# A change to a kernel

A Trainium2 kernel in raw Bass. Each change is traced through the code before it is run; then its result is given, and at the end why.

## The inputs

From the reference program:

~~~python
kernel_name = 'mk_conv_seq_d2_conv_nchw384_r2_5b8438'
~~~

The reference program's inputs, by name, type and shape:

~~~text
x: float32 [16, 192, 56, 56]
L0_conv_pw_w: float32 [192, 192]
L0_conv_pw_g: float32 [192]
L0_conv_pw_b: float32 [192]
L0_conv_pw_m: float32 [192]
L0_conv_pw_v: float32 [192]
L0_conv_dwk_w: float32 [192, 1, 13, 13]
L0_conv_dwk_g: float32 [192]
L0_conv_dwk_b: float32 [192]
L0_conv_dwk_m: float32 [192]
L0_conv_dwk_v: float32 [192]
L0_conv_dw1_w: float32 [192]
L0_conv_dw1_g: float32 [192]
L0_conv_dw1_b: float32 [192]
L0_conv_dw1_m: float32 [192]
L0_conv_dw1_v: float32 [192]
L1_conv_ln1_g: float32 [192]
L1_conv_ln1_b: float32 [192]
L1_conv_ln2_g: float32 [192]
L1_conv_ln2_b: float32 [192]
L1_conv_gamma1: float32 [192]
L1_conv_gamma2: float32 [192]
L1_conv_att_alpha: float32 [4]
L1_conv_att_w1: float32 [192, 1, 1, 1]
L1_conv_att_w3: float32 [192, 1, 3, 3]
L1_conv_att_w5: float32 [192, 1, 5, 5]
L1_conv_att_wk: float32 [192, 192]
L1_conv_att_wv: float32 [192, 192]
L1_conv_att_wr: float32 [192, 192]
L1_conv_att_wo: float32 [192, 192]
L1_conv_sp_decay: float32 [2, 192]
L1_conv_sp_first: float32 [2, 192]
L1_conv_ffn_alpha: float32 [4]
L1_conv_ffn_w1: float32 [192, 1, 1, 1]
L1_conv_ffn_w3: float32 [192, 1, 3, 3]
L1_conv_ffn_w5: float32 [192, 1, 5, 5]
L1_conv_ffn_wk: float32 [768, 192]
L1_conv_ffn_wv: float32 [192, 768]
L1_conv_ffn_wr: float32 [192, 192]
~~~

## The kernel

This version passes the check below. Parts that the changes do not touch are left out, as marked.

~~~python
from contextlib import ExitStack
import concourse.bass as bass
from concourse import mybir
F32 = mybir.dt.float32
F32R = mybir.dt.float32r
ALU = mybir.AluOpType
ACT = mybir.ActivationFunctionType
AX_X = mybir.AxisListType.X
C = 192
W = 56
HW = W * W
CT = 96
KT = C // CT
HID = 4 * C
HT = HID // 128
G = 8
NG = C // G
PJ = W // 2
K13, K5, K3 = 13, 5, 3
PITCH = 62
PXC = 2 * W
PXP = PITCH + W
JC = 4
NCH = PJ // JC
TC = JC * PXC
NQ = NCH
UNITS = 2 * NQ
ROWS_AT = [3, 5, 6, 8, 9, 11, 12]
RESIDUAL_AT = [5, 7, 8, 10, 11, 12, 13]
RING = 4
QT = HW // NQ
QW = W // NQ
LN_EPS = 1e-5
BN_EPS = 1e-5
NEG = -1e30
VEC = ["pw_v", "dwk_v", "dw1_v", "pw_g", "dwk_g", "dw1_g", "pw_b", "dwk_b", "dw1_b",
       "pw_m", "dwk_m", "dw1_m", "dw1_w", "ln1_g", "ln1_b", "ln2_g", "ln2_b", "gamma1", "gamma2",
       "dec0", "dec1", "first0", "first1"]
NV = len(VEC)
V = {n: i for i, n in enumerate(VEC)}
def band(k):
    dmax = (k // 2 + 1) // 2
    centre = 2 * PITCH * dmax + PXP - 1
    return dmax, centre, 2 * centre + 2, 2 * PITCH * 2 * dmax + PXP
def free(ap, pattern, offset=0):
    return bass.AP(ap.tensor, ap.offset + offset, [list(ap.ap[0])] + pattern)
def dram(t, offset, pattern):
    return bass.AP(t.tensor, offset, pattern)
def taps_view(ap, k, centre):
    return free(ap, [[PITCH, k], [1, k]], centre - (k // 2) * (PITCH + 1))
def rounded(ap):
    return ap.bitcast(F32R)
def split_matmul(pe, bank, w, x, start, stop):
    (w_hi, w_lo), (x_hi, x_lo) = ([rounded(p) for p in t] for t in (w, x))
    pe.matmul(bank, w_hi, x_hi, start=start, stop=False)
    pe.matmul(bank, w_hi, x_lo, start=False, stop=False)
    return pe.matmul(bank, w_lo, x_hi, start=False, stop=stop)
class Mem:
    def __init__(self, nc, ctx):
        self.nc, self.ctx = nc, ctx
    def sb(self, name, shape, dt=F32):
        return self.ctx.enter_context(self.nc.sbuf_tensor(name, shape, dt))
    def ps(self, name, shape=(128, 512)):
        return self.ctx.enter_context(self.nc.psum_tensor(name, list(shape), F32))
    def sem(self, name):
        return self.ctx.enter_context(self.nc.semaphore(name))
def pair_batch(t, B, b, offset=None):
    row = B * G * PJ
    return dram(t, b * G * PJ if offset is None else offset, [[row, PXC], [PXC * row, NG], [1, G * PJ]])
def pair_group(t, B, g):
    row = B * G * PJ
    return dram(t, g * PXC * row, [[row, PXC], [1, row]])
def copy_pairs(eng, to, of, signal):
    for r in range(2):
        tile, rest = slice(r * PITCH, r * PITCH + W), r * W
        part = []
        for ap in (to, of):
            dims = [list(d) for d in ap.ap]
            if dims[0][1] == PXP:
                part.append(ap[tile])
            else:
                part.append(bass.AP(ap.tensor, ap.offset + rest * dims[0][0], [[dims[0][0], W]] + dims[1:]))
        eng.dma_start(part[0], part[1]).then_inc(signal, 16)
def by_group(t):
    return t[:, :, :].rearrange("p (g c) j -> p g (c j)", g=NG)
def prepare(nc, ins, keep, wpw, shift_pw, f13_d, f5a_d, f5f_d, sa_d, sf_d, bias_d):
    with ExitStack() as ctx:
# ... lines 88 to 114 left out
        step = m.sem("prep_steps")
# ... lines 116 to 145 left out
        def _(dve):
            done = [0]
            def link(ins_):
                done[0] += 1
                ins_.then_inc(step, 1)
                dve.wait_ge(step, done[0])
# ... lines 152 to 157 left out
            dve.scalar_tensor_tensor(uw[:, :, :], rates[:, :, 2:4], 1.0 / HW,
                                     keep.decay[:, :, :], ALU.mult, ALU.add).then_inc(var_ready, 1)
            dve.wait_ge(root, 2)
            link(dve.reciprocal(sd[:, :, :], sd[:, :, :]))
# ... lines 162 to 210 left out
        def _(act):
# ... lines 212 to 214 left out
            act.wait_ge(var_ready, 3)
            act.activation(keep.bonus[:, :, :], uw[:, :, :], ACT.Exp).then_inc(expo, 1)
            act.wait_ge(step, folds[0])
            act.dma_start(f13_d.rearrange("(k p) n -> p k n", p=CT), f13[:, :, :]).then_inc(stored, 16)
# ... lines 219 to 224 left out
def pointwise(nc, B, x, wpw, shift_pw, xpw_d):
    with ExitStack() as ctx:
# ... lines 227 to 229 left out
        NB = 7
# ... lines 231 to 235 left out
        PAIRS = PJ // 2
        block = ctx.enter_context(nc.Block())
        def load(sp, b, u):
            sp.dma_start(xin[u][:, :, :], dram(x, b * C * HW, [[HW, CT], [CT * HW, KT], [1, HW]])
                         ).then_inc(loaded[u], 16)
        @block.sync
        def _(sp):
            load(sp, 0, 0)
            load(sp, 1, 1)
            with sp.Fori(0, B // 2 - 1) as i:
                for u in range(2):
                    sp.wait_ge(ps_ready, (i * 2 + u + 1) * PAIRS)
                    load(sp, i * 2 + (u + 2), u)
# ... lines 249 to 264 left out
        def _(dve):
            dve.sem_inc(ps_free, NB)
            with dve.Fori(0, B // 2) as i:
                for u in range(2):
                    dve.wait_ge(stored[u], i * 16 + 16)
                    for jp in range(PAIRS):
                        dve.wait_ge(ps_ready, i * (2 * PAIRS) + (u * PAIRS + jp + 1))
                        dve.tensor_tensor(
                            xp[u][:, :, 2 * jp:2 * jp + 2],
                            ps[jp % NB][0:PXC, 0:2 * C].rearrange("p (q c) -> p c q", q=2),
                            free(shift_pw[0:PXC, :], [[1, C], [0, 2]]), ALU.add).then_inc(ps_free, 1)
        @block.scalar
        def _(act):
            for u in range(2):
                act.sem_inc(stored[u], 16)
            with act.Fori(0, B // 2) as i:
                for u in range(2):
                    act.wait_ge(ps_free, i * (2 * PAIRS) + ((u + 1) * PAIRS + NB))
                    act.dma_start(pair_batch(xpw_d, B, i * 2 + u),
                                  by_group(xp[u])
                                  ).then_inc(stored[u], 16)
            for u in range(2):
                act.wait_ge(stored[u], 16 * (B // 2 + 1))
def depthwise(nc, B, name, src, parts, k, f_d, dst, bias_d, stats, flipped=False):
    dmax, centre, length, cols = band(k)
    N = B * PJ
    assert N <= 512
    with ExitStack() as ctx:
# ... lines 293 to 298 left out
        SLOTS = 4
# ... lines 300 to 319 left out
        IN = 32
        BASE = 2 * G
        step_in = PITCH if parts == PXP else W
        def channel(i, n):
            group = n // G
            return group % 2, n % G, i * (2 * G) + (n + 1), i + (group // 2 + 1)
        def rest_of_band(eng, i, n):
            u, cc, _, _ = channel(i, n)
            p = [q[0:parts, :] for q in wp[n % SLOTS]]
            eng.wait_ge(rounded_done, i * (4 * G) + (2 * n + 1))
            eng.tensor_tensor(rounded(p[1]), wt[u][0:parts, cc, :], p[0], ALU.subtract).then_inc(band_split, 1)
        @block.sync
        def _(sp):
            def place(g):
                return [g * (PXC * B * G * PJ), g * G, g * (G * length)]
            def load_input(at, u):
                whole = raw[u][:, :, :, :].rearrange("p b c j -> p (b c j)")
                group = dram(src, at[0], [[B * G * PJ, PXC], [1, B * G * PJ]])
                if parts == PXC:
                    sp.dma_start(whole[0:PXC], group).then_inc(in_loaded[u], 16)
                else:
                    copy_pairs(sp, whole, group, in_loaded[u])
            def load_bias(at, u):
                sp.dma_start(col[u][:, 0, :], dram(bias_d, at[1], [[0, PXP], [1, G]])
                             ).then_inc(in_loaded[u], 16)
            def load_bands(at, u):
                for r in range(2):
                    sp.dma_start(wt[u][r * step_in:r * step_in + W, :, :],
                                 dram(f_d, at[2] + PITCH * r, [[1, W], [length, G], [1, cols]])
                                 ).then_inc(w_loaded[u], 16)
            sp.wait_ge(zeroed, 4 if parts == PXP else 2)
            for u in range(2):
                load_input(place(u), u)
# ... lines 353 to 383 left out
        def _(pool):
            with pool.Fori(0, NG // 2) as i:
                for n in range(2 * G):
                    u, cc, _, _ = channel(i, n)
                    rest_of_band(pool, i, n)
                    pool.wait_ge(rounded_done, i * (4 * G) + (2 * n + 2))
                    p = zp[n % SLOTS]
                    pool.tensor_tensor(rounded(p[1][0:parts]), by_pair(z[u][0:parts, :, cc, :]), p[0][0:parts],
                                       ALU.subtract).then_inc(in_split, 1)
        @block.vector
        def _(dve):
# ... lines 395 to 399 left out
            dve.memset(s1[:, :], 0.0).then_inc(summed, 1)
            dve.memset(s2[:, :], 0.0).then_inc(summed, 1)
            dve.sem_inc(out_read, 2)
            by_pixel = lambda t: t[:, :, :, :].rearrange("p b c j -> p b j c")
            with dve.Fori(0, NG // 2) as i:
                for u in range(2):
                    dve.wait_ge(ps_free, i * (2 * G) + (G * (u + 2)))
                    dve.wait_ge(summed, i * 4 + (2 * u + 2))
                    dve.tensor_reduce(part[0][:, :, :], by_pixel(out[u]), AX_X, ALU.add).then_inc(reduced, 1)
                    dve.wait_ge(reduced, i * 4 + (2 * u + 1))
                    dve.tensor_add(s1[:, :], s1[:, :], flat(part[0])).then_inc(summed, 1)
                    dve.tensor_mul(sq[:, :, :, :], out[u][:, :, :, :], out[u][:, :, :, :]).then_inc(out_read, 1)
                    dve.wait_ge(out_read, i * 2 + (u + 3))
                    dve.tensor_reduce(part[1][:, :, :], by_pixel(sq), AX_X, ALU.add).then_inc(reduced, 1)
                    dve.wait_ge(reduced, i * 4 + (2 * u + 2))
                    dve.tensor_add(s2[:, :], s2[:, :], flat(part[1])).then_inc(summed, 1)
        @block.scalar
        def _(act):
# ... lines 418 to 420 left out
            def round_parts(i, n):
                u, cc, number, loads = channel(i, n)
                act.wait_ge(conv_done, i * (2 * G) + (n + 1 + BASE - SLOTS))
                if cc == 0:
                    act.wait_ge(w_loaded[u], loads * 32)
                    act.wait_ge(in_loaded[u], loads * IN)
                act.activation(rounded(wp[n % SLOTS][0][0:parts, :]), wt[u][0:parts, cc, :], ACT.Copy
                               ).then_inc(rounded_done, 1)
                act.activation(rounded(zp[n % SLOTS][0][0:parts]), by_pair(z[u][0:parts, :, cc, :]), ACT.Copy
                               ).then_inc(rounded_done, 1)
            def groups(i, last):
                for n in range(2 * G):
                    u, cc, _, _ = channel(i, n)
                    if n + AHEAD < 2 * G or not last:
                        round_parts(i, n + AHEAD)
                    if cc == 0:
                        act.wait_ge(stored[u], i * 32 + 32)
                        act.wait_ge(out_read, i * 2 + (u + 1))
                    act.wait_ge(conv_done, i * (2 * G) + (BASE + n + 1))
                    o = out[u][:, :, cc, :]
                    p = ps[cc][0:PXP, 0:N].rearrange("p (j b) -> p b j", b=B)
                    act.activation(o, p, ACT.Gelu, bias=col[u][:, 0, cc:cc + 1]).then_inc(ps_free, 1)
                    if cc == G - 1:
                        act.wait_ge(ps_free, i * (2 * G) + (G * (u + 2)))
                        copy_pairs(act, pair_group(dst, B, i * 2 + u),
                                   out[u][:, :, :, :].rearrange("p b c j -> p (b c j)"), stored[u])
            AHEAD = 3
# ... lines 448 to 454 left out
def omni(nc, B, name, src, f_d, s_d, dst, rs, ms):
    dmax, _, length, cols = band(K5)
    N = B * PJ
    assert N <= 512
    with ExitStack() as ctx:
# ... lines 460 to 464 left out
        SLOTS = 4
        wp = [[m.sb(f"{name}_band{s}_part{n}", [PXP, cols]) for n in range(2)] for s in range(SLOTS)]
        zp = [[m.sb(f"{name}_in{s}_part{n}", [PXP, PJ, B]) for n in range(2)] for s in range(SLOTS)]
        NB = 4
# ... lines 469 to 485 left out
        H = G // 2
        BASE = 2 * G
        W_LOADS, IN_LOADS = 48, 32
        flat = lambda t: t[:, :, :].rearrange("p j b -> p (j b)")
        def channel(i, n):
            group = n // G
            return group % 2, n % G, i * (2 * G) + (n + 1), i + (group // 2 + 1)
        @block.sync
        def _(sp):
            def place(g):
                return [g * (PXC * B * G * PJ), g * (G * length), g * (G * cols)]
            def load_input(at, u):
                whole = raw[u][:, :, :, :].rearrange("p b c j -> p (b c j)")
                group = dram(src, at[0], [[B * G * PJ, PXC], [1, B * G * PJ]])
                copy_pairs(sp, whole, group, in_loaded[u])
            def load_bands(at, u):
                for r in range(2):
                    sp.dma_start(wt[u][r * PITCH:r * PITCH + W, :, :],
                                 dram(f_d, at[1] + PITCH * r, [[1, W], [length, G], [1, cols]])
                                 ).then_inc(w_loaded[u], 16)
                sp.dma_start(wt[u][W:W + 1, :, :], dram(s_d, at[2], [[G * cols, 1], [cols, G], [1, cols]])
                             ).then_inc(w_loaded[u], 16)
# ... lines 508 to 537 left out
        def _(pool):
            with pool.Fori(0, NG // 2) as i:
                for n in range(2 * G):
                    u, cc, number, _ = channel(i, n)
                    pool.wait_ge(in_high, number)
                    p = zp[n % SLOTS]
                    pool.tensor_tensor(rounded(p[1][:, :, :]), z[u][:, cc], p[0][:, :, :], ALU.subtract
                                       ).then_inc(in_split, 1)
# ... lines 546 to 555 left out
            def scale(i, g, half):
                u, _, number, loads = channel(i, g * G)
                part = slice(half * H, (half + 1) * H)
                if half == 0:
                    dve.wait_ge(in_loaded[u], loads * IN_LOADS)
                    dve.wait_ge(conv_done, number + (G - 1))
                dve.tensor_mul(by_image(z[u][:, part]), raw[u][:, :, part, :], free(rs_ps, [[PJ, B], [0, H], [1, PJ]])
                               ).then_inc(scaled, 1)
            def centre_(i, g, half):
                v = z[g % 2][:, half * H:(half + 1) * H].rearrange("p c j b -> p c (j b)")
                dve.wait_ge(scaled, i * 4 + (2 * g + half + 1))
                dve.tensor_sub(v, v, free(ms_ps, [[0, H], [1, N]])).then_inc(centred, 1)
            def rest_of_band(i, n):
                u, cc, number, _ = channel(i, n)
                p = wp[n % SLOTS]
                dve.wait_ge(band_high, number)
                dve.tensor_tensor(rounded(p[1][:, :]), wt[u][:, cc, :], p[0][:, :], ALU.subtract
                                  ).then_inc(band_split, 1)
            def groups(i, last):
                for n in range(2 * G):
                    cc = n % G
                    rest_of_band(i, n)
                    if cc >= H and (n // G == 0 or not last):
                        (scale, centre_)[(cc - H) // 2](i, n // G + 1, cc % 2)
# ... lines 580 to 586 left out
        def _(act):
# ... lines 588 to 590 left out
            def round_parts(i, n):
                u, cc, number, loads = channel(i, n)
                act.wait_ge(conv_done, i * (2 * G) + (n + 1 + BASE - SLOTS))
                if cc == 0:
                    act.wait_ge(w_loaded[u], loads * W_LOADS)
                act.activation(rounded(wp[n % SLOTS][0][:, :]), wt[u][:, cc, :], ACT.Copy).then_inc(band_high, 1)
                act.wait_ge(centred, i * 4 + (2 * (n // G) + cc // H + 1))
                act.activation(rounded(zp[n % SLOTS][0][:, :, :]), z[u][:, cc], ACT.Copy
                               ).then_inc(in_high, 1)
            def groups(i, last):
                for n in range(2 * G):
                    u, cc, _, _ = channel(i, n)
                    if n + AHEAD < 2 * G or not last:
                        round_parts(i, n + AHEAD)
                    if cc == 0:
                        act.wait_ge(stored[u], i * 32 + 32)
                    act.wait_ge(conv_done, i * (2 * G) + (BASE + n + 1))
                    act.activation(out[u][:, :, cc, :], ps[n % NB][0:PXP, 0:N].rearrange("p (j b) -> p b j", b=B),
                                   ACT.Copy).then_inc(ps_free, 1)
                    if cc == G - 1:
                        act.wait_ge(ps_free, i * (2 * G) + (G * (u + 1) + NB))
                        copy_pairs(act, pair_group(dst, B, i * 2 + u),
                                   out[u][:, :, :, :].rearrange("p b c j -> p (b c j)"), stored[u])
            AHEAD = 3
# ... lines 615 to 619 left out
            for u in range(2):
                act.wait_ge(stored[u], 32 * (NG // 2 + 1))
def norm_scales(nc, name, s1, s2, minus_one, s1_d=None, s2_d=None, kept_d=None):
    with ExitStack() as ctx:
        m = Mem(nc, ctx)
# ... lines 625 to 631 left out
        step = m.sem(f"{name}_steps")
# ... lines 633 to 635 left out
        def _(sp):
            if s1_d is not None:
                sp.wait_ge(cleared, 2)
                copy_pairs(sp, s1[:, :], s1_d, loaded)
                copy_pairs(sp, s2[:, :], s2_d, loaded)
            if kept_d is not None:
                copy_pairs(sp, kept_d, s1[:, :], kept)
            sp.wait_ge(step, 5)
            sp.dma_start(s1[W:W + 1, :], minus_one).then_inc(gap_set, 16)
            sp.wait_ge(gap_set, 16)
        @block.vector
        def _(dve):
            if s1_d is not None:
                dve.memset(s1[:, :], 0.0).then_inc(cleared, 1)
                dve.memset(s2[:, :], 0.0).then_inc(cleared, 1)
                dve.wait_ge(loaded, 64)
            dve.tensor_scalar_mul(mean[:, :], s1[:, :], 1.0 / C).then_inc(step, 1)
# ... lines 653 to 657 left out
            dve.wait_ge(step, 3)
            dve.tensor_scalar(s2[:, :], s2[:, :], 0.0, LN_EPS, ALU.max, ALU.add).then_inc(var_ready, 1)
            dve.wait_ge(root, 1)
            dve.reciprocal(s2[:, :], s2[:, :]).then_inc(step, 1)
            dve.wait_ge(step, 4)
            if kept_d is not None:
                dve.wait_ge(kept, 32)
            dve.tensor_mul(s1[:, :], mean[:, :], s2[:, :]).then_inc(step, 1)
        @block.scalar
        def _(act):
            act.wait_ge(var_ready, 1)
            act.activation(s2[:, :], s2[:, :], ACT.Sqrt).then_inc(root, 1)
def transposed(bank, reverse=False):
    s = -1 if reverse else 1
    return free(bank[0:CT, :], [[PXP, JC], [s * PITCH, 2], [s, W]], PXP - 1 if reverse else 0)
def turned(bank, rows):
    return free(bank[0:rows, :], [[PXC, JC], [-1, PXC]], PXC - 1)
def by_pixel(ap):
    return ap.rearrange("p (j r w) -> p j r w", j=JC, r=2)
def attention(nc, B, keep, mix_d, y_d, sy_d, tok_d, s1_d, s2_d):
    LOW, END = 128, C - 128
    TILES = 3 * (B // 2)
    XR = NCH + 2
    CY = C + 1
    with ExitStack() as ctx:
        m = Mem(nc, ctx)
        X0 = m.sb("mix_low", [PXC, LOW, PJ])
        X2 = m.sb("mix_ends", [PXC, 2 * END, PJ])
        Y = m.sb("residual_pairs", [PXC, CY, PJ])
        x_low = m.sb("mixT_low", [LOW, XR, TC])
        x_end = m.sb("mixT_ends", [2 * END, NCH, TC])
        kS = m.sb("k_all", [128, 2, HW])
        vS = m.sb("v_all", [128, 2, HW])
        rS = m.sb("r_all", [128, 4, HW])
        s2 = m.sb("tok_square_sum", [PXC, PJ])
        junk = m.sb("tok_squares", [PXC, C])
        zu_ps = [m.ps(f"proj_ps{i}") for i in range(2)]
        o_ps = [m.ps(f"out_ps{i}") for i in range(2)]
        x_loaded = m.sem("mix_low_loaded")
        ends_loaded = m.sem("mix_ends_loaded")
        y_loaded = m.sem("residual_loaded")
        bank_ready = m.sem("projection_in_psum")
        bank_read = m.sem("projection_evacuated")
        kt_done = m.sem("k_by_column_done")
        sr_done = m.sem("receptance_ready")
        g_done = m.sem("wkv_gated")
        out_ps_ready = m.sem("attention_out_in_psum")
        tok_done = m.sem("tok_done")
        sq_done = m.sem("tok_squared")
        stored = m.sem("tok_stored")
        O = [m.sb(f"run_max{u}", [128, 1 + QT]) for u in range(RING)]
        AX = [m.sb(f"decay_exponent{u}", [128, QT]) for u in range(2)]
        A = [m.ps(f"decay_factor{u}") for u in range(2)]
        E = [m.sb(f"input_factor{u}", [128, QT]) for u in range(RING)]
        EV = [m.sb(f"input_times_v{u}", [128, QT]) for u in range(2)]
        PQ = m.ps("sums_state", (128, 2, 512))
        Q, P = PQ[:, 0, 0:QT], PQ[:, 1, 0:QT]
        decay_ps = PQ[:, 0, QT:QT + 4]
        last = [m.sb(f"sums_last{u}", [128, 2]) for u in range(RING)]
        kept = m.sem("sums_last_kept")
        decay_kept = m.sem("decay_in_psum")
        carry_done = m.sem("run_max_carried")
        o_done = m.sem("run_max_done")
        a_arg = m.sem("decay_exponent_done")
        e_arg = m.sem("input_exponent_done")
        a_exp = m.sem("decay_factor_ready")
        e_exp = m.sem("input_factor_ready")
        ev_done = m.sem("input_times_v_done")
# ... lines 726 to 732 left out
        block = ctx.enter_context(nc.Block())
        def need(eng, sem, value):
            if value > 0:
                eng.wait_ge(sem, value)
        columns_at = [p for p in range(UNITS) if p not in ROWS_AT]
        class Unit:
            def __init__(self, n, step, rows, q, position):
                self.n, self.step, self.rows, self.q, self.position = n, step, rows, q, position
                self.tile = step if rows else step - 1
                self.slot, self.way = n % RING, 0 if rows else 1
                part = 1 if self.tile % 3 == 1 else 0
                self.bonus = keep.bonus[:, part, self.way:self.way + 1]
                self.decay = keep.decay[:, part, self.way:self.way + 1]
                self.decay_ps = decay_ps[:, 2 * part + self.way:2 * part + self.way + 1]
            def count(self, before=0):
                return self.n + 1 - before
        steps, line = [], []
        for step in range(TILES + 1):
# ... lines 751 to 760 left out
        def near(unit, distance):
            n = unit.n + distance
            return line[n] if 0 <= n < len(line) else None
        def turns(step):
            return (2, 1, 0)[step % 3]
        entry = {}
        for step in range(TILES):
# ... lines 768 to 770 left out
                        entry["project", step, t, o] = len(entry)
                if t + 2 < NCH:
                    for half in range(turns(step)):
                        entry["turn", step, t + 2, half] = len(entry)
        def bank(e):
            return zu_ps[e % 2]
        def low_slot(image, t):
            return (NCH * image + t) % XR
        def finished(step):
            pair, kind = divmod(step - 3, 3)
            return 2 * pair + kind if step >= 3 and kind < 2 else None
        def group_at(step, position):
            if step == TILES:
                return position - 1 if position > 0 else None
            return RESIDUAL_AT.index(position) if position in RESIDUAL_AT else None
        def part_of(t, unit):
            if unit.rows:
                return t[:, unit.tile % 2, unit.q * QT:(unit.q + 1) * QT].rearrange("p (a b) -> p a b", b=W)
            by_column = t[:, unit.tile % 2, :].rearrange("p (r w) -> p w r", r=W)
            return by_column[:, unit.q * QW:(unit.q + 1) * QW, :]
        def grid(t):
            return t[:, 0:QT].rearrange("p (a b) -> p a b", b=W)
        @block.sync
        def _(sp):
            row = B * G * PJ
            LG, EG = LOW // G, END // G
            def groups(t, b, first, count):
                return dram(t, b * G * PJ + first * PXC * row, [[row, PXC], [PXC * row, count], [1, G * PJ]])
            def in_groups(t, count):
                return t.rearrange("p (g c) j -> p g (c j)", g=count)
            def load_low(image):
                sp.dma_start(in_groups(X0[:, :, :], LG), groups(mix_d, image, 0, LG)).then_inc(x_loaded, 16)
            def load_ends(pair):
                for n in range(2):
                    sp.dma_start(in_groups(X2[:, n * END:(n + 1) * END, :], EG), groups(mix_d, 2 * pair + n, LG, EG)
                                 ).then_inc(ends_loaded, 16)
            def load_y(image):
                sp.dma_start(in_groups(Y[:, 0:C, :], NG), groups(y_d, image, 0, NG)).then_inc(y_loaded, 16)
                sp.dma_start(Y[:, C, :], dram(sy_d, image * PJ, [[B * PJ, PXC], [1, PJ]])).then_inc(y_loaded, 16)
            def store(image):
                sp.wait_ge(sq_done, PJ * (image + 1))
                sp.dma_start(groups(tok_d, image, 0, NG), in_groups(Y[:, 0:C, :], NG)).then_inc(stored, 16)
                for d, t in ((s1_d, Y[:, C, :]), (s2_d, s2[:, :])):
                    sp.dma_start(dram(d, image * PJ, [[B * PJ, PXC], [1, PJ]]), t).then_inc(stored, 16)
                sp.wait_ge(stored, 48 * (image + 1))
                if image + 1 < B:
                    load_y(image + 1)
            load_low(0)
            load_ends(0)
            load_y(0)
            for step in range(TILES + 2):
                pair, kind = divmod(step, 3)
                if step < TILES and kind < 2 and 2 * pair + kind + 1 < B:
                    sp.wait_ge(bank_ready, entry["turn", step, NCH - 1, turns(step) - 1] + 1)
                    load_low(2 * pair + kind + 1)
                    if kind == 0 and 2 * pair + 2 < B:
                        load_ends(pair + 1)
                if finished(step) is not None:
                    store(finished(step))
        @block.tensor
        def _(pe):
            def turn(step, t):
                for half in range(turns(step)):
                    e = entry["turn", step, t, half]
                    need(pe, bank_read, e - 1)
                    for jj in range(JC):
                        tr = pe.transpose(bank(e)[:, jj * PXC:(jj + 1) * PXC], (X0, X2)[half][:, :, JC * t + jj],
                                          keep.ident[0:PXC, 0:PXC])
                    tr.then_inc(bank_ready, 1)
            def project(step, t):
                pair, kind = divmod(step, 3)
                low = [x_low[:, low_slot(2 * pair + n, t), :] for n in range(2)]
                for o in range(3):
# ... lines 844 to 853 left out
                    pe.matmul(to[:, 0:TC], keep.w_end[:, o, part * 128:(part + 1) * 128], x_end[:, t, :],
                              start=False, stop=True).then_inc(bank_ready, 1)
            def project_out(image, group):
                pair, n = divmod(image, 2)
                att = [rS[:, tile % 4, :] for tile in (3 * pair + 2 * n, 3 * pair + 1)]
# ... lines 859 to 892 left out
        def _(act):
            def mix(step, t, half):
                if t >= NCH or half >= turns(step):
                    return
                e = entry["turn", step, t, half]
                pair, kind = divmod(step, 3)
                to = (x_low[:, low_slot(2 * pair + kind, t), :], x_end[:, t, :])[half]
                act.wait_ge(bank_ready, e + 1)
                act.activation(to, turned(bank(e), 128), ACT.Copy).then_inc(bank_read, 1)
            def evacuate(step, t, o):
                if t == 0 and o == 0:
                    need(act, g_done, step - 1)
                e = entry["project", step, t, o]
                act.wait_ge(bank_ready, e + 1)
                to = (kS[:, step % 2, :], vS[:, step % 2, :], rS[:, step % 4, :])[o]
                act.activation(to[:, TC * t:TC * (t + 1)], bank(e)[:, 0:TC], ACT.Copy).then_inc(bank_read, 1)
            def receptance(step):
                act.wait_ge(bank_read, entry["project", step, NCH - 1, 2] + 1)
                act.activation(rS[:, step % 4, :], rS[:, step % 4, :], ACT.Sigmoid).then_inc(sr_done, 1)
                act.preload_act_table_set("natural_log_exp_and_others")
            def input_factor(unit):
                act.wait_ge(e_arg, unit.count())
                act.activation(E[unit.slot][:, :], E[unit.slot][:, :], ACT.Exp).then_inc(e_exp, 1)
            def decay_factor(unit):
                act.wait_ge(a_arg, unit.count())
                need(act, p_done, unit.count(2))
                act.activation(A[unit.slot % 2][:, 0:QT], AX[unit.slot % 2][:, :], ACT.Exp, bias=unit.decay
                               ).then_inc(a_exp, 1)
            def log(unit):
                e = E[unit.slot][:, :]
                act.wait_ge(d_done, unit.count())
                act.activation(e, e, ACT.Ln).then_inc(ln_done, 1)
            def invert(unit):
                e = E[unit.slot][:, :]
                act.wait_ge(ln_done, unit.count())
                act.activation(e, e, ACT.Exp, scale=-1.0).then_inc(rec_done, 1)
            def column_k(unit):
                if unit is None or unit.rows:
                    return
                if unit.q == 0:
                    act.wait_ge(bank_read, entry["project", unit.tile, NCH - 1, 0] + 1)
                need(act, wkv_done, unit.count(RING))
                act.activation(grid(E[unit.slot]), part_of(kS, unit), ACT.Copy).then_inc(kt_done, 1)
            def squares(image, group):
                for j in range(JC * group, JC * (group + 1)):
                    act.wait_ge(tok_done, image * (PJ // 2) + j // 2 + 1)
                    need(act, sq_done, image * PJ + j)
                    act.activation(junk[:, :], Y[:, 0:C, j], ACT.Square, accum_out=s2[:, j:j + 1]
                                   ).then_inc(sq_done, 1)
            for step in range(TILES + 1):
                done = finished(step)
                rows = step < TILES
                if rows:
                    for half in range(2):
                        mix(step, 0, half)
                if step == 0:
                    for half in range(2):
                        mix(step, 1, half)
                    for t in range(2):
                        for o in range(3):
                            evacuate(step, t, o)
                        for half in range(2):
                            mix(step, t + 2, half)
                    input_factor(line[0])
                    decay_factor(line[0])
                for unit in steps[step]:
# ... lines 959 to 982 left out
                    if done is not None:
                        group = group_at(step, unit.position - 1)
                        if group is not None:
                            squares(done, group)
                if done is not None:
                    if step == TILES:
                        squares(done, NCH - 2)
                    squares(done, NCH - 1)
            for group in range(NCH):
                squares(B - 1, group)
        @block.gpsimd
        def _(pool):
            def exponents(unit):
                need(pool, wkv_done, unit.count(RING))
                pool.wait_ge(o_done, unit.count())
                o, e = O[unit.slot], E[unit.slot]
                k = kS[:, unit.tile % 2, unit.q * QT:(unit.q + 1) * QT] if unit.rows else e[:, :]
                pool.tensor_tensor(e[:, :], k, o[:, 1:1 + QT], ALU.subtract).then_inc(e_arg, 1)
                pool.wait_ge(carry_done, unit.count())
                need(pool, a_exp, unit.count(2))
                pool.tensor_tensor(AX[unit.slot % 2][:, :], o[:, 0:QT], o[:, 1:1 + QT], ALU.subtract
                                   ).then_inc(a_arg, 1)
            def weigh(unit):
                if unit.rows:
                    pool.wait_ge(bank_read, entry["project", unit.tile, unit.q, 1] + 1)
                    need(pool, wkv_done, unit.count(2))
                else:
                    pool.wait_ge(wkv_done, max(unit.count(2), unit_of[unit.tile, True, NQ - 1].count()))
                pool.wait_ge(e_exp, unit.count())
                pool.tensor_tensor(grid(EV[unit.slot % 2]), grid(E[unit.slot]), part_of(vS, unit), ALU.mult
                                   ).then_inc(ev_done, 1)
            def divide(unit):
                pool.wait_ge(n_done, unit.count())
                pool.wait_ge(rec_done, unit.count())
                pool.tensor_tensor(part_of(vS, unit), grid(EV[unit.slot % 2]), grid(E[unit.slot]), ALU.mult
                                   ).then_inc(wkv_done, 1)
            exponents(line[0])
# ... lines 1020 to 1031 left out
        def _(dve):
            dve.tensor_copy(decay_ps, keep.decay[:, :, :].rearrange("p k n -> p (k n)")).then_inc(decay_kept, 1)
            dve.wait_ge(decay_kept, 1)
            def run_max(unit):
                if unit.rows:
                    dve.wait_ge(bank_read, entry["project", unit.tile, unit.q, 0] + 1)
                    k = kS[:, unit.tile % 2, unit.q * QT:(unit.q + 1) * QT]
                else:
                    dve.wait_ge(kt_done, unit.tile * NQ + unit.q + 1)
                    k = E[unit.slot][:, :]
                o = O[unit.slot]
                if unit.q == 0:
                    dve.memset(o[:, 0:1], NEG).then_inc(carry_done, 1)
                    start = NEG
                else:
                    former = unit_of[unit.tile, unit.rows, unit.q - 1]
                    dve.wait_ge(o_done, former.count())
                    start = O[former.slot][:, QT:QT + 1]
                    dve.tensor_copy(o[:, 0:1], start).then_inc(carry_done, 1)
                dve.tensor_tensor_scan(o[:, 1:1 + QT], free(unit.decay_ps, [[0, QT]]), k, start,
                                       ALU.add, ALU.max).then_inc(o_done, 1)
            def scan(unit, n, state, added):
                start = last[unit_of[unit.tile, unit.rows, unit.q - 1].slot][:, n:n + 1] if unit.q else 0.0
                return dve.tensor_tensor_scan(state, A[unit.slot % 2][:, 0:QT], added[:, :], start,
                                              ALU.mult, ALU.add)
            def sums(unit):
                dve.wait_ge(e_exp, unit.count())
                dve.wait_ge(a_exp, unit.count())
                need(dve, kept, unit.count(1))
                need(dve, d_done, unit.count(1))
                scan(unit, 0, Q, E[unit.slot]).then_inc(q_done, 1)
                dve.wait_ge(ev_done, unit.count())
                need(dve, n_done, unit.count(1))
                scan(unit, 1, P, EV[unit.slot % 2]).then_inc(p_done, 1)
            def outputs(unit):
                e, ev = E[unit.slot][:, :], EV[unit.slot % 2][:, :]
                dve.wait_ge(q_done, unit.count())
                dve.scalar_tensor_tensor(e, e, unit.bonus, Q, ALU.mult, ALU.add
                                         ).then_inc(d_done, 1)
                dve.wait_ge(p_done, unit.count())
                dve.scalar_tensor_tensor(ev, ev, unit.bonus, P, ALU.mult, ALU.add
                                         ).then_inc(n_done, 1)
                dve.tensor_copy(last[unit.slot][:, :], PQ[:, :, QT - 1]).then_inc(kept, 1)
            def gate(tile):
                r = rS[:, tile % 4, :]
                dve.wait_ge(sr_done, tile + 1)
                dve.wait_ge(wkv_done, unit_of[tile, False, NQ - 1].count())
                dve.tensor_tensor(r, vS[:, tile % 2, :], r, ALU.mult).then_inc(g_done, 1)
            def add_residual(image, group):
                if group == 0:
                    dve.wait_ge(y_loaded, 32 * (image + 1))
                for jp in (2 * group, 2 * group + 1):
                    dve.wait_ge(out_ps_ready, image * (PJ // 2) + jp + 1)
                    y = Y[:, :, 2 * jp:2 * jp + 2]
                    dve.tensor_tensor(y, o_ps[jp % 2][0:PXC, 0:2 * CY].rearrange("p (q c) -> p c q", q=2), y, ALU.add
                                      ).then_inc(tok_done, 1)
            for n in range(2):
                run_max(line[n])
            for step in range(TILES + 1):
                done = finished(step)
                for unit in steps[step]:
                    if unit.position == 1 and step > 1:
                        gate(step - 2)
                    sums(unit)
                    outputs(unit)
                    if near(unit, 2) is not None:
                        run_max(near(unit, 2))
                    if done is not None:
                        group = group_at(step, unit.position)
                        if group is not None:
                            add_residual(done, group)
            add_residual(B - 2, NCH - 1)
            gate(TILES - 1)
            for group in range(NCH):
                add_residual(B - 1, group)
def feed_forward(nc, B, ins, keep, mix_d, tok_d, out):
    C0, C1 = 128, C - 128
    with ExitStack() as ctx:
        m = Mem(nc, ctx)
        X = [m.sb(f"ffn_mix{u}", [PXC, C, PJ]) for u in range(2)]
        T = [m.sb(f"ffn_tok{u}", [PXC, C, PJ]) for u in range(2)]
        wk = [m.sb(f"ffn_wk{n}", [128, HID]) for n in range(2)]
        wr = [m.sb(f"ffn_wr{n}", [128, C]) for n in range(2)]
        wv = m.sb("ffn_wv", [128, HT, C])
        gam = m.sb("gamma2", [128, C])
        wk_hi = [m.sb(f"ffn_wk{n}_high", [128, HID]) for n in range(2)]
        wk_lo = [m.sb(f"ffn_wk{n}_rest", [128, HID]) for n in range(2)]
        WIDE = C + C
        wr_parts = [m.sb(f"ffn_wr{n}_parts", [128, WIDE]) for n in range(2)]
        wv_parts = m.sb("ffn_wv_parts", [128, HT, WIDE])
        HI, LO, HI_LO, HI1 = slice(0, C0), slice(2 * C1 + C0, WIDE), slice(C0, 2 * C1 + C0), slice(C0, C)
# ... lines 1123 to 1125 left out
        KW = 3
# ... lines 1127 to 1163 left out
        CH = 2 * NCH
        W_LOADS = 128
        def hidden_bank(n, h):
            return h_ps[((HT + 1) * n + 1 + h) % 2]
        def r_bank(n):
            return h_ps[(HT + 1) * n % 2]
        @block.tensor
        def _(pe):
            pe.wait_ge(w_split, 8)
            def turn(i, n, src, banks, free_sem, ready):
                u, t = n // NCH % 2, n % NCH
                pe.wait_ge(free_sem, i * (CH * 2) + (2 * n + 2))
                for c in range(2):
                    rows, part = ((C0, slice(0, C0)), (C1, slice(C0, C)))[c]
                    for jj in range(JC):
                        tr = pe.transpose(banks[c][0:rows, jj * PXC:(jj + 1) * PXC],
                                          src[u][:, part, JC * t + jj], keep.ident[0:PXC, 0:PXC])
                    tr.then_inc(ready, 1)
            def product(bank, w, x, start, stop=False):
                return pe.matmul(bank, rounded(w), rounded(x), start=start, stop=stop)
            def of_input(n, bank, w0_hi, w0_lo, w1_hi, w1_lo):
                hi, lo = x0[n % 2]
                end = x1[n % 2]
                product(bank, w0_hi, hi[:, :], True)
                product(bank, w0_hi, lo[:, :], False)
                product(bank, w0_lo, hi[:, :], False)
                product(bank, w1_hi, end[:, :], False)
                return product(bank, w1_lo, end[:, :], False, True)
            def images(i, last):
                for n in range(CH):
# ... lines 1194 to 1211 left out
                    if n + 1 < CH or not last:
                        if (n + 1) % NCH == 0:
                            pe.wait_ge(x_loaded[(n + 1) // NCH % 2], i * 16 + (16 if n + 1 < CH else 32))
                        turn(i, n + 1, X, z_ps, xl_ready, zt_ready)
                    if n % NCH == 0:
# ... lines 1217 to 1240 left out
        def _(act):
# ... lines 1242 to 1250 left out
            def high_of_mix(i, n):
                act.wait_ge(zt_ready, i * (CH * 2) + (2 * n + 1))
                act.activation(rounded(x0[n % 2][0][:, :]), turned(z_ps[0], C0), ACT.Copy).then_inc(xh_ready, 1)
                act.wait_ge(zt_ready, i * (CH * 2) + (2 * n + 2))
                act.activation(rounded(x1[n % 2][0:C1, :]), turned(z_ps[1], C1), ACT.Copy).then_inc(xh_ready, 1)
            def images(i, last):
                for n in range(CH):
# ... lines 1258 to 1265 left out
                    for h in range(HT):
                        act.wait_ge(relu_done, i * (CH * HT) + (HT * n + h + 1 + HT))
                        act.activation(whole[h % KW][:, :], whole[h % KW][:, :], ACT.Square).then_inc(kk_ready, 1)
                        act.wait_ge(kk_ready, i * (CH * HT) + (HT * n + h + 1))
                        act.activation(rounded(kk[n % 2][0][:, h, :]), whole[h % KW][:, :], ACT.Copy
# ... lines 1271 to 1281 left out
        def _(pool):
# ... lines 1283 to 1297 left out
            def images(i, last):
                for n in range(CH):
                    for h in range(HT):
                        pool.wait_ge(kh_ready, i * (CH * HT) + (HT * n + h + 1))
                        pool.tensor_tensor(rounded(kk[n % 2][1][:, h, :]), whole[h % KW][:, :],
                                           kk[n % 2][0][:, h, :], ALU.subtract).then_inc(kl_ready, 1)
            with pool.Fori(0, B // 2 - 1) as i:
                images(i, False)
            images(B // 2 - 1, True)
        @block.vector
        def _(dve):
# ... lines 1309 to 1313 left out
            for to, of in ((end[:, C:C + C1], end[:, C0:C]), (end[:, LO], end[:, HI]),
                           (wk_lo[1][C1:128, :], wk_hi[1][C1:128, :])):
                dve.tensor_tensor(rounded(to), of, of, ALU.subtract).then_inc(w_split, 1)
            dve.sem_inc(relu_done, HT)
            dve.sem_inc(gv_done, 4)
# ... lines 1319 to 1323 left out
            def rest_of_mix(i, n):
                hi, lo = x0[n % 2]
                end = x1[n % 2]
                dve.wait_ge(xh_ready, i * (CH * 2) + (2 * n + 1))
                dve.tensor_tensor(rounded(lo[:, :]), turned(z_ps[0], C0), hi[:, :], ALU.subtract).then_inc(xl_ready, 1)
                dve.wait_ge(xh_ready, i * (CH * 2) + (2 * n + 2))
                dve.tensor_tensor(rounded(end[C1:2 * C1, :]), turned(z_ps[1], C1), end[0:C1, :], ALU.subtract
                                  ).then_inc(xl_ready, 1)
# ... lines 1332 to 1368 left out
            def load(b, u):
                sp.dma_start(by_group(X[u]), pair_batch(mix_d, B, b)).then_inc(x_loaded[u], 16)
                sp.dma_start(by_group(T[u]), pair_batch(tok_d, B, b)).then_inc(t_loaded[u], 16)
            def images(i, reload):
                for n in range(CH):
                    u, t = n // NCH, n % NCH
                    at = [i * (2 * C * HW) + (u * C * HW + t * TC + c * C0 * HW) for c in range(2)]
                    if reload:
                        at = [sp.snap(a) for a in at]
                    sp.wait_ge(res_done, i * (CH * 2) + (2 * n + 2 + 2))
                    for c in range(2):
                        sp.dma_start(dram(out, at[c], [[HW, (C0, C1)[c]], [1, TC]]), res[n % 2][c][:, :]
                                     ).then_inc(stored[n % 2], 16)
                    if t == NCH - 1 and reload:
                        load(i * 2 + (u + 2), u)
# ... lines 1384 to 1391 left out
    def __init__(self, outer, m):
        self.ident = outer.sb("identity", [PXP, PXP])
        self.w_low = m.sb("kvr_weights_low", [128, 3, C])
        self.w_end = m.sb("kvr_weights_ends", [128, 3, 3 * 128])
        self.wo = m.sb("attention_out_weights", [128, 3, C + 1])
        self.decay = m.sb("wkv_decay", [128, 2, 2])
        self.bonus = m.sb("wkv_bonus", [128, 2, 2])
def build(nc, B, ins, out, debug=None):
    scratch = lambda name, shape: (debug or {}).get(name) or nc.dram_tensor(name, shape, F32).ap()
# ... lines 1401 to 1478 left out
def kernel(**inputs):
    import concourse.bacc as bacc
    from concourse.bass_utils import run_bass_kernel_spmd
    arrays = layout(inputs)
    B = arrays["x"].shape[0]
    nc = bacc.Bacc("TRN2", target_bir_lowering=False, num_devices=1)
    ins = {n: nc.dram_tensor(n, a.shape, mybir.dt.from_np(a.dtype), kind="ExternalInput").ap()
           for n, a in arrays.items()}
    out = nc.dram_tensor("out", [B, C, W, W], F32, kind="ExternalOutput").ap()
    build(nc, B, ins, out)
    return run_bass_kernel_spmd(nc, [arrays], core_ids=[0]).results[0]["out"]
~~~

## The check

Each version is built for the chip and then run in the instruction-level simulator with its race detector on. The run must end, and the outputs must be finite and agree with the reference within bounds. A version can fail by a data race, a semaphore race, a deadlock, NaN or inf, wrong values, a read of memory that it has not written, or a refusal by the build. The simulator fills memory that was never written with NaN and refuses most reads of bytes that still belong to an earlier tile.

## Change 1, to the kernel above

~~~diff
--- before.py
+++ after.py
@@ -690,7 +690,7 @@
         vS = m.sb("v_all", [128, 2, HW])
         rS = m.sb("r_all", [128, 4, HW])
         s2 = m.sb("tok_square_sum", [PXC, PJ])
-        junk = m.sb("tok_squares", [PXC, C])
+        squared = m.sb("tok_squares", [PXC, C, JC])
         zu_ps = [m.ps(f"proj_ps{i}") for i in range(2)]
         o_ps = [m.ps(f"out_ps{i}") for i in range(2)]
         x_loaded = m.sem("mix_low_loaded")
@@ -703,10 +703,11 @@
         g_done = m.sem("wkv_gated")
         out_ps_ready = m.sem("attention_out_in_psum")
         tok_done = m.sem("tok_done")
-        sq_done = m.sem("tok_squared")
+        squared_ready = m.sem("tok_squared")
+        sq_done = m.sem("tok_squares_summed")
         stored = m.sem("tok_stored")
         O = [m.sb(f"run_max{u}", [128, 1 + QT]) for u in range(RING)]
-        AX = [m.sb(f"decay_exponent{u}", [128, QT]) for u in range(2)]
+        AX = m.sb("decay_exponent", [128, QT])
         A = [m.ps(f"decay_factor{u}") for u in range(2)]
         E = [m.sb(f"input_factor{u}", [128, QT]) for u in range(RING)]
         EV = [m.sb(f"input_times_v{u}", [128, QT]) for u in range(2)]
@@ -783,6 +784,12 @@
             if step == TILES:
                 return position - 1 if position > 0 else None
             return RESIDUAL_AT.index(position) if position in RESIDUAL_AT else None
+        def squares_before(step, position):
+            if step < TILES and position < 2:
+                former, group = finished(step - 1), NCH - 2 + position
+                return (former, group) if former is not None else None
+            image, group = finished(step), group_at(step, position - 2)
+            return (image, group) if image is not None and group is not None else None
         def part_of(t, unit):
             if unit.rows:
                 return t[:, unit.tile % 2, unit.q * QT:(unit.q + 1) * QT].rearrange("p (a b) -> p a b", b=W)
@@ -808,7 +815,7 @@
                 sp.dma_start(in_groups(Y[:, 0:C, :], NG), groups(y_d, image, 0, NG)).then_inc(y_loaded, 16)
                 sp.dma_start(Y[:, C, :], dram(sy_d, image * PJ, [[B * PJ, PXC], [1, PJ]])).then_inc(y_loaded, 16)
             def store(image):
-                sp.wait_ge(sq_done, PJ * (image + 1))
+                sp.wait_ge(sq_done, NCH * (image + 1))
                 sp.dma_start(groups(tok_d, image, 0, NG), in_groups(Y[:, 0:C, :], NG)).then_inc(stored, 16)
                 for d, t in ((s1_d, Y[:, C, :]), (s2_d, s2[:, :])):
                     sp.dma_start(dram(d, image * PJ, [[B * PJ, PXC], [1, PJ]]), t).then_inc(stored, 16)
@@ -916,7 +923,7 @@
             def decay_factor(unit):
                 act.wait_ge(a_arg, unit.count())
                 need(act, p_done, unit.count(2))
-                act.activation(A[unit.slot % 2][:, 0:QT], AX[unit.slot % 2][:, :], ACT.Exp, bias=unit.decay
+                act.activation(A[unit.slot % 2][:, 0:QT], AX[:, :], ACT.Exp, bias=unit.decay
                                ).then_inc(a_exp, 1)
             def log(unit):
                 e = E[unit.slot][:, :]
@@ -934,11 +941,10 @@
                 need(act, wkv_done, unit.count(RING))
                 act.activation(grid(E[unit.slot]), part_of(kS, unit), ACT.Copy).then_inc(kt_done, 1)
             def squares(image, group):
-                for j in range(JC * group, JC * (group + 1)):
-                    act.wait_ge(tok_done, image * (PJ // 2) + j // 2 + 1)
-                    need(act, sq_done, image * PJ + j)
-                    act.activation(junk[:, :], Y[:, 0:C, j], ACT.Square, accum_out=s2[:, j:j + 1]
-                                   ).then_inc(sq_done, 1)
+                act.wait_ge(tok_done, image * (PJ // 2) + 2 * (group + 1))
+                need(act, sq_done, image * NCH + group)
+                act.activation(squared[:, :, :], Y[:, 0:C, JC * group:JC * (group + 1)], ACT.Square
+                               ).then_inc(squared_ready, 1)
             for step in range(TILES + 1):
                 done = finished(step)
                 rows = step < TILES
@@ -999,8 +1005,8 @@
                 k = kS[:, unit.tile % 2, unit.q * QT:(unit.q + 1) * QT] if unit.rows else e[:, :]
                 pool.tensor_tensor(e[:, :], k, o[:, 1:1 + QT], ALU.subtract).then_inc(e_arg, 1)
                 pool.wait_ge(carry_done, unit.count())
-                need(pool, a_exp, unit.count(2))
-                pool.tensor_tensor(AX[unit.slot % 2][:, :], o[:, 0:QT], o[:, 1:1 + QT], ALU.subtract
+                need(pool, a_exp, unit.count(1))
+                pool.tensor_tensor(AX[:, :], o[:, 0:QT], o[:, 1:1 + QT], ALU.subtract
                                    ).then_inc(a_arg, 1)
             def weigh(unit):
                 if unit.rows:
@@ -1085,6 +1091,10 @@
                     y = Y[:, :, 2 * jp:2 * jp + 2]
                     dve.tensor_tensor(y, o_ps[jp % 2][0:PXC, 0:2 * CY].rearrange("p (q c) -> p c q", q=2), y, ALU.add
                                       ).then_inc(tok_done, 1)
+            def sum_squares(image, group):
+                dve.wait_ge(squared_ready, image * NCH + group + 1)
+                dve.tensor_reduce(s2[:, JC * group:JC * (group + 1)], squared[:, :, :].rearrange("p c j -> p j c"),
+                                  AX_X, ALU.add).then_inc(sq_done, 1)
             for n in range(2):
                 run_max(line[n])
             for step in range(TILES + 1):
@@ -1094,6 +1104,9 @@
                         gate(step - 2)
                     sums(unit)
                     outputs(unit)
+                    squares_of = squares_before(step, unit.position)
+                    if squares_of is not None:
+                        sum_squares(*squares_of)
                     if near(unit, 2) is not None:
                         run_max(near(unit, 2))
                     if done is not None:
@@ -1102,8 +1115,13 @@
                             add_residual(done, group)
             add_residual(B - 2, NCH - 1)
             gate(TILES - 1)
+            for group in range(NCH - 2, NCH):
+                sum_squares(B - 2, group)
             for group in range(NCH):
                 add_residual(B - 1, group)
+                if group > 0:
+                    sum_squares(B - 1, group - 1)
+            sum_squares(B - 1, NCH - 1)
 def feed_forward(nc, B, ins, keep, mix_d, tok_d, out):
     C0, C1 = 128, C - 128
     with ExitStack() as ctx:
~~~

### Trace

1. The hunks, in order.
- `junk [PXC, C]` becomes `squared [PXC, C, JC]`, that is 112 x 192 x 4.
- Semaphore `squared_ready` takes the hardware name `tok_squared`; `sq_done` is now `tok_squares_summed`.
- `AX` goes from two tiles of 448 floats to one.
- `squares_before(step, position)` is new.
- `store` waits for `NCH * (image + 1)`, 7 per image instead of 28.
- `decay_factor` reads the single `AX`; the pool's `exponents` writes it after `need(pool, a_exp, unit.count(1))`.
- `squares` on ACT is one activation per group, increments `squared_ready` and needs `sq_done >= image * 7 + group`.
- `sum_squares` on DVE waits for `squared_ready`, reduces into `s2` and increments `sq_done`. Its calls are placed inside the unit loop and in the tail.

2. Space. Bytes per partition in attention before the change: X0 14336, X2 14336, Y 21616, x_low 16128, x_end 12544, kS 25088, vS 25088, rS 50176, s2 112, junk 768, O 7184, AX 3584, E 7168, EV 3584, last 32. These sum to 201744. The keep tiles add 472 + 2304 + 4608 + 2316 + 16 + 16 = 9732, giving 211476. The change adds 3072 - 768 and removes 1792, a net +512, giving 211988. The Trainium skill puts the usable space at about 208 KiB, so less than 1 KiB remains on the printed tiles. Lines of attention and build are left out and could hold small tiles; the printed lines fit.

3. Is the single `AX` ordered? For unit n, the pool waits for `a_exp >= n`, so ACT has finished reading unit n-1's exponent before the overwrite. ACT waits for `a_arg >= n+1` before reading. For n=0 the need is 0 and is skipped; for n=1 it is 1. Both directions are covered. Can this wait close a cycle? `decay_factor(n-1)` needs `p_done >= n-2`, which is the sum of unit n-3, and that needs `weigh(n-3)`, far behind. The pool's loop order is in the left-out lines; nothing printed blocks it.

4. Are the new operands legal and matched? `Y[:, 0:C, 4g:4g+4]` is 112 x 192 x 4, as is `squared`. The reduce reads `p j c`, reduces the innermost 192 and writes 112 x 4 of `s2`. All are fp32 in SBUF, on ACT and DVE. Every byte of `squared` is written by ACT before `squared_ready` rises. No fault.

5. Races on `squared`, `s2` and `Y`. ACT's write for group g waits until `sq_done` counts all earlier reduces, so the write follows the read. ACT's `tok_done` wait is image*14 + 2(g+1), which matches the two `jp` increments per group. `store` reads `s2` after 7 sums. The next image's first sum follows `add_residual` group 0 on ACT's `squared_ready` chain, which follows `y_loaded`, which follows `stored >= 48*(image+1)`. Closed by `sp.wait_ge(stored, 48 * (image + 1))`.

6. Which groups does DVE sum in an ordinary finishing step, say step 3 with image 0? `squares_before(3, p)` for p >= 2 takes `group_at(3, p-2)`. RESIDUAL_AT is [5,7,8,10,11,12,13], so p = 7, 9, 10, 12, 13 give groups 0, 1, 2, 3, 4. At step 4, p = 0 and 1 give `finished(3)` = 0 with groups 5 and 6. All seven are present. Step 4 finishes image 1, and its groups 5 and 6 fall to step 5. Step 5 finishes none.

7. Does ACT wait forever at an ordinary boundary? ACT squares group 5 at position 13, needing sum 4, which DVE does at position 13 after `outputs`. ACT's group 6 at the end of the step needs sum 5, which DVE does at the next step's position 0 after `sums` of that unit. That unit's factors must already have been issued by ACT. `input_factor(line[0])` and `decay_factor(line[0])` before the loop suggest a one-unit lead, but the lines that carry it on are left out. This place stays unproved, with no sign of a fault.

8. The last step, TILES = 3B/2. `finished(TILES)`: TILES-3 = 3(B/2-1), kind 0, image B-2. It has only the seven column units of the last tile. Which positions do they take? The definition is left out, but printed calls fix it. `add_residual` uses `position - 1` for position > 0 and is followed by `add_residual(B - 2, NCH - 1)`, group 6. For tok_done to reach 14 per image in order, the positions must supply groups 0..5, so they are 0..6. ACT agrees: `group_at(step, unit.position - 1)` gives groups 0..4 at positions 2..6, then `squares(done, NCH - 2)` is group 5 and `squares(done, NCH - 1)` group 6.

9. DVE at step TILES. `step < TILES` is false, so `group_at(TILES, position - 2)` is taken: `position - 3` when position > 2.
- positions 0, 1, 2: None
- position 3: group 0
- position 4: group 1
- position 5: group 2
- position 6: group 3

After the loop the tail is `for group in range(NCH - 2, NCH)`, groups 5 and 6. Is group 4 summed anywhere else? The next calls are for image B-1. No call sums group 4 of image B-2.

10. Follow the counts, with base b = 7(B-2). Every earlier image contributes seven sums, so `sq_done` is b before this image and b+4 after position 6. ACT squares group 4 needing `sq_done >= b+4`; that holds, and `squared_ready` becomes b+5. ACT then runs `squares(B-2, 5)`, which needs `sq_done >= b+5`. DVE runs `add_residual(B-2, 6)`, `gate(TILES - 1)`, then `sum_squares(B-2, 5)`, which waits for `squared_ready >= b+6`. ACT holds at `sq_done` = b+4 and DVE holds at `squared_ready` = b+5. Neither semaphore has another incrementer.

11. Could `add_residual(B-2, 6)` or the gate stop DVE sooner? The tok_done and out_ps_ready counts are unchanged, and the gate's inputs do not need the blocked ACT squares as far as printed: `sr_done` for the last tile comes in an earlier step. Even if one did stop DVE, it would still be a hang. SP's `store(B-2)` waits for b+7, which never arrives.

12. Weighing. AX reuse, `squared` reuse, `s2` reuse and the operands close on printed waits. Space is tight but within the limit. The skipped group 4 in the last step leaves ACT and DVE waiting on each other on every schedule and for any even B, so the forecast is a deadlock near the end of attention.

Verdict before the run: it deadlocks (chance of passing: 4 in 100).

### Result

The version deadlocked.

~~~text
DeadlockException: Deadlock detected!
simulate(): machine quiescent with 43 timeline(s) still parked — deadlock:
  core 0 I-11570: parked on SemWait { wait: SyncWait { sync_type: semaphore, id: 161, ant_name: Some("tok_squares_summed"), wait_mode: sem_ge_imm, wait_value: Some(103), wait_reg: None }, receive_overhead_ns: 8 }
  core 0 I-22167: parked on SemWait { wait: SyncWait { sync_type: semaphore, id: 160, ant_name: Some("tok_squared"), wait_mode: sem_ge_imm, wait_value: Some(104), wait_reg: None }, receive_overhead_ns: 7 }
  core 0 I-22227: parked on SemWait { wait: SyncWait { sync_type: semaphore, id: 96, ant_name: Some("barrier_Pool_Activation_PE_DVE_SP_gather"), wait_mode: sem_ge_imm, wait_value: Some(4), wait_reg: None }, receive_overhead_ns: 8 }
  core 0 I-2749: parked on SemWait { wait: SyncWait { sync_type: semaphore, id: 161, ant_name: Some("tok_squares_summed"), wait_mode: sem_ge_imm, wait_value: Some(105), wait_reg: None }, receive_overhead_ns: 0 }
  core 0 I-6379: parked on SemWait { wait: SyncWait { sync_type: semaphore, id: 159, ant_name: Some("tok_done"), wait_mode: sem_ge_imm, wait_value: Some(211), wait_reg: None }, receive_overhead_ns: 29 }
[cut]
~~~

## Trying a fix

Steps 9 and 10 found it; B is 16. ACT parks on `tok_squares_summed` 103 (98 + 5), DVE on `tok_squared` 104, and `store` on 105. No call sums group 4 of image 14; the tail's `range(NCH - 2, NCH)` must also supply it, before group 5.

~~~diff
--- before.py
+++ after.py
@@ -1116,5 +1116,5 @@
             add_residual(B - 2, NCH - 1)
             gate(TILES - 1)
-            for group in range(NCH - 2, NCH):
+            for group in range(NCH - 3, NCH):
                 sum_squares(B - 2, group)
             for group in range(NCH):
~~~

With group 4 summed first, `sq_done` reaches 103, and groups 5 and 6 follow in turn to 105, which frees `store` and the last image's load. Image 15 then alternates `add_residual` and `sum_squares` with matching counts. DVE was already past the gate, and the added wait of 103 on `squared_ready` is met, since ACT's group 4 had raised it to b+5 (step 10). Space and the number of semaphores stay the same. The remaining risk is a race or wrong value in the part that never ran. Chance of passing: 93 in 100.

The patched version passed the check.

The run confirms that the tail starting at `NCH - 3` ends the stall and that image 15 then completes without a race or wrong values; the patched version was not run on a chip. The patch cures the fault: it adds the missing reduce, and with it the four columns of `s2` that group 4 owes. It gives up no part of the change, and no other printed place needs the same mending.

## Why change 1 failed

A wait needs an increment that does not stand behind it; the rule comes from the code, where each engine runs its own stream in order. Before the change ACT both squared and summed through `accum_out`, so its `sq_done` wait counted only its own earlier increments and needed no reduce by DVE. A chip would hang too (not run): the Trainium skill's page on debugging hangs lists unsatisfiable semaphore waits as a cause.

The trace in hindsight. The forecast was right. Steps 9 and 10 decided it and hold: the group that no call sums, then the two engines each held one count short.

Step 8 inferred the seven positions of the last step from printed calls, with their definition left out; the counts in the message agree with it. Step 7 left the ordinary step boundary unproved, and step 3 did not see the pool's loop order. The stall came only at image 14, after all earlier images, and the patched version completes with both unchanged, which settles them for the check. That the tiles of step 2 fit is also borne out, since both versions were built; the sum of 211988 bytes itself was not printed.

To carry over. When per-group work is moved to another engine with a lag in position, list the groups that the shortened last step and its tail cover, and check that every group of the last images appears exactly once and that the semaphore count is complete.
